# A change to a kernel

A Trainium2 kernel in raw Bass. Each change is traced through the code before it is run; then its result is given, and at the end why.

## The inputs

From the reference program:

~~~python
kernel_name = 'mk_gnn_resnorm_d2_gnn_r8_33d477'
~~~

The reference program's inputs, by name, type and shape:

~~~text
x: float32 [384, 1024]
src: int32 [6528]
dst: int32 [6528]
edge_type_5: int32 [6528]
edge_type_8: int32 [6528]
L0_gnn_edge_type_weights: float32 [4]
L0_gnn_wq: float32 [1024, 1024]
L0_gnn_bq: float32 [1024]
L0_gnn_wk: float32 [1024, 1024]
L0_gnn_bk: float32 [1024]
L0_gnn_wv: float32 [1024, 1024]
L0_gnn_bv: float32 [1024]
L0_gnn_wiq: float32 [1024, 1024]
L0_gnn_biq: float32 [1024]
L0_gnn_wik: float32 [1024, 1024]
L0_gnn_bik: float32 [1024]
L0_gnn_wiv: float32 [1024, 1024]
L0_gnn_biv: float32 [1024]
L0_gnn_wo: float32 [1024, 1024]
L0_gnn_bo: float32 [1024]
L1_gnn_weight: float32 [8, 1024, 1024]
L1_gnn_root: float32 [1024, 1024]
L1_gnn_bias: float32 [1024]
L1_gnn_w_gate: float32 [2048, 1024]
L1_gnn_b_gate: float32 [1024]
~~~

## The kernel

This version passes the check below. Parts that the changes do not touch are left out, as marked.

~~~python
import concourse.bass as bass
from concourse import mybir
from contextlib import ExitStack
F32 = mybir.dt.float32
F32R = mybir.dt.float32r
BF16 = mybir.dt.bfloat16
F16 = mybir.dt.float16
I32 = mybir.dt.int32
ALU = mybir.AluOpType
ACT = mybir.ActivationFunctionType
AX = mybir.AxisListType
P = 128
N = 384
NT = N // P
D = 1024
KT = D // P
H = 16
DH = D // H
E = 6528
EC = E // P
R = 8
EPS = 1e-5
HALF = 512
UNIT = KT * P
RING = 4
# ... lines 26 to 28 left out
U_WO = 6 * KT
U_ROOT = 7 * KT
U_REL = 8 * KT
U_GX = U_REL + R * KT
# ... lines 33 to 35 left out
WARM_UP = 20
LATE = 26
# ... lines 38 to 45 stand in the diff
PLACES = R * PAIRS
ABSENT = -1e30
SCORE_SCALE = 1.0 / (DH ** 0.5)
# ... lines 49 to 54 left out
SCORE_BEHIND = (6, 8, 10, 12, 17, 19)
NARROW = 4
EARLY = len(SCORE_BEHIND)
V_BANK = (0, 1, 4, 5, 6, 7)
def build(nc, x_nat, x_t, edges, keys_src, keys_dst, type_w, bias_f, bo, bias, b_gate, weights, out):
    ctx = ExitStack()
    with ctx:
# ... lines 62 to 64 left out
        def region(size):
            at = place[0]
            place[0] += (size + 31) // 32 * 32
            return at
        def sb(name, cols, dt, at=None, parts=P):
            size = cols * (2 if dt in (BF16, F16) else 4)
            if at is None:
                at = region(size)
            return nc.alloc_sbuf_tensor_at(name, [parts, cols], dt, offset=at)
# ... lines 74 to 76 left out
        ACTS = KT * N
        z1 = region(2 * 3 * ACTS * 4)
        z1b = z1 + 3 * ACTS * 4
        z2 = region(4 * ACTS * 4 + 6 * P * 4)
# ... lines 81 to 83 left out
        early = z1b + 2 * ACTS * 4
        erow_i = sb("erow_i", 4 * P, I32, early, EC)
# ... lines 86 to 93 stand in the diff
        logit_b = sb("logit_b", 2 * N, F32, z1b + 2 * NT * N * 4)
        prob = [sb(f"prob{i}", NT * N, F32, at) for i, at in enumerate((z1b, z1b + NT * N * 4, z1 + 4 * NT * N * 4, z1 + 5 * NT * N * 4))]
# ... lines 96 to 99 left out
        a_cnt = sb("a_cnt", R * NT * N, F32, z1)
        a_lo = sb("a_lo", R * NT * N, F32R, z1)
        x1h_hi = sb("x1h_hi", ACTS, F32R, z1b)
        x1h_lo = sb("x1h_lo", ACTS, F32R, z1b + ACTS * 4)
        rcount = sb("rcount", R * N, F32, z1b + 2 * ACTS * 4)
        u_nat = sb("u_nat", ACTS, F32, z1)
# ... lines 106 to 114 stand in the diff
        ut_hi = sb("ut_hi", ACTS, F32R, z2)
        ut_lo = sb("ut_lo", ACTS, F32R, z2 + ACTS * 4)
        result = sb("result", ACTS, F32, z2 + 2 * ACTS * 4)
        mean_hi = sb("mean_hi", 2 * N, F32R, z2 + 3 * ACTS * 4)
        mean_lo = sb("mean_lo", 2 * N, F32R, z2 + 3 * ACTS * 4 + 2 * N * 4)
        x1 = sb("x1", ACTS, F32, z2 + 3 * ACTS * 4)
# ... lines 121 to 129 left out
        mask_late = sb("mask_late", PAIRS, F32, z3)
        mask_kept = sb("mask_kept", PAIRS, F32, z3 + PAIRS * 4)
        xt_raw = sb("xt_raw", ACTS, F32, z1)
        zeros = sb("zeros", N, BF16)
        ident = sb("ident", P, F32)
        ones = sb("ones", P, F32)
# ... lines 136 to 149 stand in the diff
        counted = sb("counted", 1, I32)
        junk = sb("junk", P, F32)
        bias_col = sb("bias_col", 6 * KT, F32)
        tw = sb("tw", 4, F32)
        tw2 = sb("tw2", 4, F32)
        tw3 = sb("tw3", 4, F32)
# ... lines 156 to 163 left out
        assert place[0] <= nc.sbuf_usable_end, (place[0], nc.sbuf_usable_end)
        bank = [ctx.enter_context(nc.psum_tensor(f"bank{i}", [P, HALF], F32)) for i in range(8)]
        def sem(name):
            return ctx.enter_context(nc.semaphore(name))
        raw_loaded = [sem(f"raw_loaded{j}") for j in range(RING)]
        hi_split = sem("hi_split")
# ... lines 170 to 181 stand in the diff
        same_found = sem("same_found")
        value_made = sem("value_made")
        mask_placed = sem("mask_placed")
        late_placed = sem("late_placed")
        count_placed = sem("count_placed")
# ... lines 187 to 190 left out
        a_loaded = sem("a_loaded")
        const_made = sem("const_made")
# ... lines 193 to 197 left out
        cols_turned = sem("cols_turned")
        dve = sem("dve")
        counted_made = sem("counted_made")
        tw_act = sem("tw_act")
        tw_dve = sem("tw_dve")
# ... lines 203 to 229 left out
        ones_made = sem("ones_made")
# ... lines 231 to 234 left out
        cnt_taken = sem("cnt_taken")
        rc_made = sem("rc_made")
# ... lines 237 to 247 left out
        tanh_made = sem("tanh_made")
        z_summed = sem("z_summed")
# ... lines 250 to 266 stand in the diff
        def x1t_tile(x1t, t, half):
            return x1t[:, half * (ACTS // 2):(half + 1) * (ACTS // 2)]\
                .rearrange("p (k n) -> p k n", k=KT // 2)[:, :, t * P:(t + 1) * P]
        def score_bank(g, e):
            return bank[(2 if g < NARROW or g % 2 else 0) + e]
# ... lines 272 to 289 left out
        def _(sp):
            for c in range(XC):
                s = slice(c * ACTS // XC, (c + 1) * ACTS // XC)
                sp.dma_start(xt_raw[:, s], x_t[:, s]).then_inc(x_loaded[c], 16)
                if c == 0:
                    sp.dma_start(raw[:, 0:UNIT], weights[0]).then_inc(raw_loaded[0], 16)
            for j in range(1, RING):
                sp.dma_start(raw[:, j * UNIT:(j + 1) * UNIT], weights[j]).then_inc(raw_loaded[j], 16)
            def load(u, j):
                sp.wait_ge(lo_split, u - RING + 1)
# ... lines 300 to 318 stand in the diff
            sp.dma_start(row_bias[:, :], bias.partition_broadcast(P)).then_inc(rb_loaded, 16)
            with sp.Fori(U_REL // RING, U_GU // RING) as i:
                for j in range(RING):
                    load(i * RING + j, j)
            sp.wait_ge(u_made, 2 * NT)
            sp.dma_start(row_bias[:, :], b_gate.partition_broadcast(P)).then_inc(bg_loaded, 16)
# ... lines 325 to 327 left out
            for n in range(2 * NT):
                sp.wait_ge(out_made, n + 1)
                sp.dma_start(out[n // 2][:, n % 2 * HALF:(n % 2 + 1) * HALF],
                             result[:, n * HALF:(n + 1) * HALF]).then_inc(stored, 16)
            sp.wait_ge(stored, 16 * 2 * NT)
        @block.gpsimd
        def _(pool):
            g = nc.gpsimd
            g.memset(ident[:, :], 0.0).then_inc(const_made, 1)
            g.memset(ones[:, :], 1.0).then_inc(const_made, 1)
            g.memset(nhalf[:, :], -0.5).then_inc(const_made, 1)
            g.iota(spare_i[:, 0:1], pattern=[[0, 1]], base=P * PAIRS, channel_multiplier=1).then_inc(const_made, 1)
            g.iota(spare_i[:, 1:2], pattern=[[0, 1]], base=P * PLACES, channel_multiplier=1).then_inc(const_made, 1)
            pool.wait_ge(const_made, 5)
            g.affine_select(out=ident[:, :], in_=ident[:, :], compare_op=ALU.not_equal, fill=1.0, base=0,
                            pattern=[[-1, P]], channel_multiplier=1).then_inc(const_made, 1)
            g.affine_select(out=later[:, :], in_=ones[:, :], compare_op=ALU.is_gt, fill=0.0, base=0,
                            pattern=[[1, P]], channel_multiplier=-1).then_inc(const_made, 1)
            g.memset(nothing[:, :], 0.0).then_inc(const_made, 1)
            g.memset(absent[:, :], ABSENT).then_inc(const_made, 1)
            def split_lo(u, j):
# ... lines 349 to 372 stand in the diff
                group = group_start(EARLY_GROUPS, c)
# ... lines 374 to 380 stand in the diff
                                     mask_value[:, c:c + 1], None).then_inc(mask_sent, 16)
            def send_late(c):
                group = group_start(LATE_GROUPS, c)
                if group is not None:
                    pool.wait_ge(late_placed, group + 1)
                if c == LATE:
                    pool.wait_ge(late_cleared, 16)
# ... lines 388 to 391 left out
            def send_count(c):
                group = group_start(COUNT_GROUPS, c)
                if group is not None:
                    pool.wait_ge(count_placed, group + 1)
                if c == 0:
                    pool.wait_ge(count_cleared, 16 * R)
                else:
                    pool.wait_ge(count_sent, 16 * c)
                g.indirect_dma_start(count_table, bass.IndirectOffsetOnAxis(ap=place_at[:, EC + c:EC + c + 1], axis=0),
                                     found[:, EC + c:EC + c + 1], None, compute_op=ALU.add).then_inc(count_sent, 16)
# ... lines 402 to 408 left out
            pool.dma_start(mask[:, :], mask_image).then_inc(mask_loaded, 16)
            pool.wait_ge(late_sent, 16 * (EC - LATE))
            pool.wait_ge(unit_done, U_F2)
            pool.dma_start(mask_late[:, :], late_image).then_inc(mask_loaded, 16)
            for c in range(LATE, LATE + ALONE):
                send_count(c)
            counted_to = LATE + ALONE
            for g_ in range(PAIRED):
                pool.wait_ge(rsum, g_ + 1)
# ... lines 418 to 434 stand in the diff
                pool.wait_ge(var_made, n + 1)
                t = n % NT
# ... lines 437 to 439 left out
                g.tensor_tensor(shift[:, t:t + 1], negmean[:, t:t + 1], rstd[:, t:t + 1],
                                ALU.mult).then_inc(shift_made, 1)
# ... lines 442 to 453 left out
        def _(act):
            a = nc.scalar
            def split_hi(u, j, i):
                act.wait_ge(raw_loaded[j], 16 * (i + 1))
                s = slice(j * UNIT, (j + 1) * UNIT)
                a.activation(w_hi[:, s], raw[:, s], ACT.Copy).then_inc(hi_split, 1)
            def split_unit(u):
                if u < UNITS:
# ... lines 462 to 468 stand in the diff
                s = slice(c * ACTS // XC, (c + 1) * ACTS // XC)
                act.wait_ge(x_loaded[c], 16)
                a.activation(xt_hi[:, s], xt_raw[:, s], ACT.Copy).then_inc(x_hi, 1)
                if c == 0:
                    split_unit(0)
            for u in range(1, RING):
                split_unit(u)
            act.wait_ge(tw_dve, 1)
            a.activation(tw2[:, :], tw2[:, :], ACT.Exp).then_inc(tw_act, 1)
            act.wait_ge(tw_dve, 2)
            a.activation(tw2[:, :], tw2[:, :], ACT.Ln).then_inc(tw_act, 1)
            def split_next(first_round, j, lead=0):
                act.wait_ge(raw_loaded[j % RING], (first_round + (j - lead) // RING + 2) * 16)
                s = slice(j % RING * UNIT, (j % RING + 1) * UNIT)
                a.activation(w_hi[:, s], raw[:, s], ACT.Copy).then_inc(hi_split, 1)
            def take_tile(u, j):
# ... lines 485 to 497 stand in the diff
                split_next(2 * 2, j)
            for i in range(2):
                if i == 0:
                    act.wait_ge(mask_placed, len(EARLY_GROUPS))
                    act.wait_ge(late_placed, len(LATE_GROUPS))
                else:
                    act.wait_ge(count_placed, len(COUNT_GROUPS))
# ... lines 505 to 510 left out
            def take_v(t):
                act.wait_ge(*((v_summed, t + 1) if t < NT - 1 else (unit_done, U_WO)))
                for n in (2 * t, 2 * t + 1):
                    a.activation(v2_hi[:, n * HALF:(n + 1) * HALF], bank[V_BANK[n]][:, :], ACT.Copy).then_inc(v_hi, 1)
            def softmax(g):
                if g % NT == 0 and g >= 2 * NT:
                    act.wait_ge(p_turned, 2 * (g - NT))
                for e in range(2):
                    n = 2 * g + e
                    act.wait_ge(logit_made, n + 1)
                    a.activation(prob_tile(g, e), logit_slot(n), ACT.Exp, scale=-1.0, bias=low_at(n),
                                 accum_out=sum_at(n)).then_inc(exp_done, 1)
# ... lines 523 to 557 left out
            a.activation(ones_r[:, :], ones[:, :], ACT.Copy).then_inc(ones_made, 1)
# ... lines 559 to 565 left out
            def take_x1t(t):
                for half in range(2):
                    act.wait_ge(x1_turned, 2 * t + half + 1)
                    a.activation(x1t_tile(x1t_hi, t, half), turned(t, half), ACT.Copy).then_inc(x1t_hi_made, 1)
            def take_counts(n):
                act.wait_ge(cnt_summed, n + 1)
                r = n % R
                a.activation(rcount[:, r * N:(r + 1) * N], bank[6 + r % CNT_BANKS][:, 0:N],
                             ACT.Copy).then_inc(cnt_taken, 1)
            apply_norm(0, slice(0, D), x1, x1_made)
            take_x1t(0)
            for r in range(R // 2):
                take_counts(r)
            apply_norm(1, slice(D, 2 * D), x1, x1_made)
            take_x1t(1)
            for r in range(R // 2, R):
                take_counts(r)
            apply_norm(2, slice(2 * D, 3 * D), x1, x1_made)
            split_unit(U_ROOT + 2)
            take_x1t(2)
            split_unit(U_ROOT + RING - 1)
            a.activation(x1h_hi[:, :], x1[:, :], ACT.Copy).then_inc(x1h_hi_made, 1)
            for u in range(U_ROOT + RING, U_REL - 1):
                split_unit(u)
            act.wait_ge(counted_made, 1)
            stands = act.value_load(counted[0:1, 0:1], min_val=0, max_val=1)
            with act.If(stands == 0):
                a.activation(a_cnt[:, :], a_hi[:, :].bitcast(F32), ACT.Copy).then_inc(a_hi_made, 1)
                act.wait_ge(a_hi_made, 1)
                a.activation(a_hi[:, :], a_cnt[:, :], ACT.Copy).then_inc(a_hi_made, 1)
                for r in range(R):
                    take_counts(R + r)
            for u in range(U_REL - 1, U_REL + RING - 1):
                split_unit(u)
            def take_mean(n, k):
                act.wait_ge(mean_scaled, n + 1)
                act.wait_ge(unit_done, n + (U_REL - 1))
                b = k % 2
                a.activation(mean_hi[:, b * N:(b + 1) * N], bank[6 + b][:, 0:N],
                             ACT.Copy).then_inc(mean_hi_made, 1)
# ... lines 606 to 627 left out
        def _(v):
            d = nc.vector
            chained = [0]
            def after(ins):
                chained[0] += 1
                ins.then_inc(dve, 1)
                v.wait_ge(dve, chained[0])
# ... lines 635 to 637 left out
            d.memset(sm[:, :], 0.0).then_inc(same_found, 1)
            def first_lo(u):
                v.wait_ge(hi_split, u + 1)
                s = slice(u * UNIT, (u + 1) * UNIT)
                d.tensor_tensor(w_lo[:, s], raw[:, s], w_hi[:, s], ALU.subtract).then_inc(lo_split, 1)
            def next_lo(u):
                v.wait_ge(lo_split, u)
# ... lines 645 to 650 stand in the diff
                d.tensor_tensor(xt_lo[:, s], xt_raw[:, s], xt_hi[:, s], ALU.subtract).then_inc(x_ready, 1)
                if c == 0:
# ... lines 653 to 694 stand in the diff
                    hi, lo = t1_hi[:, u * N:(u + 1) * N], t1_lo[:, u * N:(u + 1) * N]
                else:
# ... lines 697 to 717 stand in the diff
                kind = cols[:, C_KIND:C_KIND + EC]
                after(d.tensor_scalar(mask_value[:, :], kind, 0.0, tw[:, 0:1], ALU.is_equal, ALU.mult))
                for n in range(1, 4):
                    after(d.tensor_scalar(kind_value[:, :], kind, float(n), tw[:, n:n + 1], ALU.is_equal, ALU.mult))
                    ins = d.tensor_tensor(mask_value[:, :], mask_value[:, :], kind_value[:, :], ALU.add)
                    if n < 3:
                        after(ins)
                    else:
# ... lines 726 to 748 stand in the diff
                                         ALU.is_gt, ALU.mult))
            after(d.tensor_tensor(mask[:, :], mask_kept[:, :], mask_late[:, :], ALU.add))
# ... lines 751 to 774 left out
            def take_o_lo(p):
                v.wait_ge(o_hi_made, p + 1)
                s = slice(p * N, (p + 1) * N)
                d.scalar_tensor_tensor(o_lo[:, s], bank[7][:, 0:N], bias_col[:, 5 * KT + p:5 * KT + p + 1],
                                       o_hi[:, s], ALU.add, ALU.subtract).then_inc(o_ready, 1)
# ... lines 780 to 792 left out
            logits(4)
            take_v_lo(1)
# ... lines 795 to 801 stand in the diff
                if EARLY <= g + 1 < PAIRED:
                    logits(g + 1)
                if g - TURN < PAIRED:
                    take_pt_lo(g - TURN)
                if EARLY <= g < PAIRED:
# ... lines 807 to 809 left out
            for t in range(NT):
                ins = d.tensor_tensor(x1[:, t * D:(t + 1) * D], x1[:, t * D:(t + 1) * D], row_bias[:, :],
# ... lines 812 to 827 left out
            for t in range(NT):
                if t < NT - 1:
                    v.wait_ge(wo_summed, t + 1)
                else:
                    v.wait_ge(unit_done, U_ROOT)
                for half in range(2):
                    s = slice(t * D + half * HALF, t * D + (half + 1) * HALF)
                    d.tensor_tensor(x1[:, s], bank[2 * t + half][:, :], x1[:, s], ALU.add).then_inc(res_made, 1)
                v.wait_ge(res_made, 2 * (t + 1))
                for half in range(2):
                    row_stats(t, half, x1)
                norm_stats(t)
                if t == 1:
                    take_x1t_lo(0)
            v.wait_ge(cnt_taken, R)
            after(d.tensor_reduce(most[:, :], rcount[:, :], AX.X, ALU.max))
            d.tensor_scalar(counted[:, :], most[:, :], EXACT, None, ALU.is_lt).then_inc(counted_made, 1)
            for t in range(1, NT):
                take_x1t_lo(t)
            v.wait_ge(x1h_hi_made, 1)
            d.tensor_tensor(x1h_lo[:, :], x1[:, :], x1h_hi[:, :], ALU.subtract).then_inc(x1h_ready, 1)
            v.wait_ge(counted_made, 1)
            stands = v.value_load(counted[0:1, 0:1], min_val=0, max_val=1)
            with v.If(stands == 0):
                v.wait_ge(a_hi_made, 2)
                d.tensor_tensor(a_lo[:, :], a_cnt[:, :], a_hi[:, :], ALU.subtract).then_inc(a_ready, 1)
                v.wait_ge(cnt_taken, 2 * R)
            after(d.tensor_scalar(rcount[:, :], rcount[:, :], 1.0, None, ALU.max))
            d.reciprocal(rcount[:, :], rcount[:, :]).then_inc(rc_made, 1)
            v.wait_ge(rc_made, 1)
            with v.Fori(0, R) as r:
                for k in range(KT):
                    n = r * KT + (k + 1)
                    b = k % 2
                    v.wait_ge(agg_done, n)
                    d.tensor_tensor(bank[6 + b][:, 0:N], bank[6 + b][:, 0:N], rcount[:, bass.ds(r * N, N)],
                                    ALU.mult).then_inc(mean_scaled, 1)
                    v.wait_ge(mean_hi_made, n)
                    d.tensor_tensor(mean_lo[:, b * N:(b + 1) * N], bank[6 + b][:, 0:N],
                                    mean_hi[:, b * N:(b + 1) * N], ALU.subtract).then_inc(mean_ready, 1)
            v.wait_ge(rb_loaded, 16)
            for n in range(2 * NT):
                if n // 2 < NT - 1:
                    v.wait_ge(u_summed, n // 2 + 1)
# ... lines 872 to 874 left out
                d.tensor_tensor(u_nat[:, s], bank[n][:, :], row_bias[:, (n % 2) * HALF:(n % 2 + 1) * HALF],
                                ALU.add).then_inc(u_made, 1)
# ... lines 877 to 903 left out
        def _(pe):
# ... lines 905 to 909 left out
            def f_unit(u, j, src_hi, src_lo, at, piecewise=False):
                pe.wait_ge(lo_split, u + 1)
                for k in range(KT):
# ... lines 913 to 916 left out
                    last = three(bank[j % RING][:, 0:N], w_hi[:, w], w_lo[:, w], src_hi[:, m], src_lo[:, m],
# ... lines 918 to 920 left out
            with pe.Fori(0, WARM_UP // 4):
                for _ in range(4):
# ... lines 923 to 937 stand in the diff
                    f_unit(i * RING + j, j, xt_hi, xt_lo, 0)
# ... lines 939 to 1061 left out
            def count(n, with_lo):
                r = n % R
                if n >= CNT_BANKS:
                    pe.wait_ge(cnt_taken, n - CNT_BANKS + 1)
                dst = bank[6 + r % CNT_BANKS][:, 0:N]
                for t in range(NT):
                    m = slice((r * NT + t) * N, (r * NT + t + 1) * N)
                    last = mm(dst, ones_r[:, :], a_hi[:, m], start=t == 0, stop=t == NT - 1 and not with_lo)
                if with_lo:
                    for t in range(NT):
                        m = slice((r * NT + t) * N, (r * NT + t + 1) * N)
                        last = mm(dst, ones_r[:, :], a_lo[:, m], start=False, stop=t == NT - 1)
                last.then_inc(cnt_summed, 1)
            pe.wait_ge(ones_made, 1)
            pe.wait_ge(a_loaded, 16)
            turn_x1(0)
            for r in range(R // 2):
                count(r, False)
            for t in range(NT):
                if t == 0:
                    pe.wait_ge(x1t_ready, 2)
                elif t == 1:
                    for r in range(R // 2, R):
                        count(r, False)
                    turn_x1(2)
                    pe.wait_ge(x1t_ready, 4)
                else:
                    pe.wait_ge(x1t_ready, 6)
                for k in range(2):
                    if t == 0:
                        pe.wait_ge(lo_split, U_ROOT + k + 1)
                    last = n_tile(k * UNIT, x1t_hi, x1t_lo, k * N, t, k == 0, False)
                    if t == NT - 1:
                        last.then_inc(unit_done, 1)
                if t == 0:
                    turn_x1(1)
            for k in range(2, KT - 1):
                n_unit(U_ROOT + k, x1t_hi, x1t_lo, k, False, False)
            def sum_edges(k, at, with_lo):
                dst = bank[6 + k % 2][:, 0:N]
                for s_ in range(NT):
                    s = slice(s_ * D + k * P, s_ * D + (k + 1) * P)
                    m = slice(at + s_ * N, at + (s_ + 1) * N) if isinstance(at, int) else bass.ds(at + s_ * N, N)
# ... lines 1105 to 1109 left out
            def relations(with_lo):
# ... lines 1111 to 1113 left out
                def weigh_mean(n, k):
                    pe.wait_ge(mean_ready, n + 2)
                    pe.wait_ge(lo_split, n + (U_REL + 1))
# ... lines 1117 to 1213 left out
~~~

## The check

Each version is built for the chip and then run in the instruction-level simulator with its race detector on. The run must end, and the outputs must be finite and agree with the reference within bounds. A version can fail by a data race, a semaphore race, a deadlock, NaN or inf, wrong values, a read of memory that it has not written, or a refusal by the build. The simulator fills memory that was never written with NaN and refuses most reads of bytes that still belong to an earlier tile.

## Change 1, to the kernel above

~~~diff
--- before.py
+++ after.py
@@ -38,8 +38,10 @@
 EARLY_GROUPS = ((0, 5), (5, 10), (10, 15), (15, 20), (20, LATE))
 LATE_GROUPS = ((26, 31), (31, 36), (36, 41), (41, 46), (46, EC))
 COUNT_GROUPS = EARLY_GROUPS + LATE_GROUPS
-FIND_FROM = 4
-ALONE = 10
+FIND_FROM = 3
+ALONE = 4
+BEHIND_UNITS = 2
+RELS = 16
 LATER = 256.0
 EXACT = 4096.0
 PAIRS = NT * N
@@ -86,8 +88,7 @@
         erow_h = sb("erow_h", P, I32, early + 4 * P * 4, EC)
         erow_a = sb("erow_a", P, F32, early + 5 * P * 4, EC)
         erow_k = sb("erow_k", 2 * P, I32, early + 6 * P * 4, EC)
-        erow_f = sb("erow_f", 3 * P, F32, early + 8 * P * 4, EC)
-        no_diag = sb("no_diag", P, F32, early + 11 * P * 4)
+        erow_f = sb("erow_f", 4 * P, F32, early + 8 * P * 4, EC)
         nothing = sb("nothing", PAIRS, F32, z1 + 2 * ACTS * 4)
         absent = sb("absent", PAIRS, F32, z1 + 2 * ACTS * 4 + PAIRS * 4)
         logit_a = sb("logit_a", 2 * NT * N, F32, z1)
@@ -106,9 +107,9 @@
         gated = sb("gated", ACTS, F32, z1 + ACTS * 4)
         fixed = sb("fixed", ACTS, F32, z1 + 2 * ACTS * 4)
         KEY = ACTS // P
-        key2 = [sb("key2_a", KEY * P, F32, z2), sb("key2_b", KEY * P, F32, z2 + 2 * ACTS * 4),
-                sb("key2_c", (EC - 2 * KEY) * P, F32, z2 + 4 * ACTS * 4 + 3 * P * 4)]
-        key3 = [sb("key3_a", KEY * P, F32, z2 + ACTS * 4), sb("key3_b", (EC - KEY) * P, F32, z2 + 3 * ACTS * 4)]
+        pairs = [sb("pairs_a", KEY * P, I32, z2), sb("pairs_b", KEY * P, I32, z2 + 2 * ACTS * 4),
+                 sb("pairs_c", (EC - 2 * KEY) * P, I32, z2 + 4 * ACTS * 4 + 3 * P * 4)]
+        keys = [sb("keys_a", KEY * P, F32, z2 + ACTS * 4), sb("keys_b", (EC - KEY) * P, F32, z2 + 3 * ACTS * 4)]
         t2_hi = sb("t2_hi", 2 * ACTS, F32R, z2)
         t2_lo = sb("t2_lo", 2 * ACTS, F32R, z2 + 2 * ACTS * 4)
         a_hi = sb("a_hi", R * NT * N, F32R, z2)
@@ -136,14 +137,15 @@
         ones_r = sb("ones_r", P, F32R)
         later = sb("later", P, F32)
         same = sb("same", P, F32)
-        cols = sb("cols", 3 * EC, F32)
-        C_PAIR, C_PLACE, C_KIND = (i * EC for i in range(3))
+        cols = sb("cols", 4 * EC, F32)
+        C_PAIR, C_PLACE, C_KIND, C_KEY = (i * EC for i in range(4))
         spare_i = sb("spare_i", 2, I32)
         spare = sb("spare", 2, F32)
         to_spare = sb("to_spare", 2 * EC, F32)
         found = sb("found", 2 * EC, F32)
         moved = sb("moved", 2 * EC, F32)
         place_at = sb("place_at", 2 * EC, I32)
+        diag = sb("diag", NT, F32)
         mask_value = sb("mask_value", EC, F32)
         kind_value = sb("kind_value", EC, F32)
         most = sb("most", 1, F32)
@@ -170,12 +172,14 @@
         lo_split = sem("lo_split")
         unit_done = sem("unit_done")
         x_loaded = [sem(f"x_loaded{c}") for c in range(XC)]
+        edges_loaded = sem("edges_loaded")
         small_loaded = sem("small_loaded")
         rows_made = sem("rows_made")
         rows_stored = sem("rows_stored")
-        key2_loaded = sem("key2_loaded")
-        key3_loaded = sem("key3_loaded")
-        absent_made = sem("absent_made")
+        keys_loaded = sem("keys_loaded")
+        pairs_made = sem("pairs_made")
+        diag_made = sem("diag_made")
+        diag_placed = sem("diag_placed")
         late_cleared = sem("late_cleared")
         mask_cleared = sem("mask_cleared")
         count_cleared = sem("count_cleared")
@@ -250,17 +254,27 @@
         out_made = sem("out_made")
         stored = sem("stored")
         FIRST_LO = 2
-        key_rows = nc.dram_tensor("key_rows", (2, E), F32, kind="Internal").ap()
-        mask_table = nc.dram_tensor("mask_table", (P * PAIRS + P, 1), F32, kind="Internal").ap()
+        key_row = nc.dram_tensor("key_row", (1, E), F32, kind="Internal").ap()
+        mask_memory = nc.dram_tensor("mask_table", (P * PAIRS + P, 1), F32, kind="Internal")
+        mask_table = mask_memory.ap()
+        mask_diag = bass.AP(mask_memory, 0, [[PAIRS + 1, P], [N + P, NT]])
         count_table = nc.dram_tensor("count_table", (P * PLACES + P, 1), F32, kind="Internal").ap()
         late_table = nc.dram_tensor("late_table", (P * PAIRS + P, 1), F32, kind="Internal").ap()
         late_image = late_table[0:P * PAIRS, :].rearrange("(p n) a -> p (n a)", p=P)
         mask_image = mask_table[0:P * PAIRS, :].rearrange("(p n) a -> p (n a)", p=P)
         count_image = count_table[0:P * PLACES, :].rearrange("(p n) a -> p (n a)", p=P)
-        def key2_row(c):
-            return key2[c // KEY][:, c % KEY * P:(c % KEY + 1) * P]
-        def key3_row(c):
-            return key3[min(c // KEY, 1)][:, (c if c < KEY else c - KEY) * P:(c + 1 if c < KEY else c + 1 - KEY) * P]
+        def pair_row(c):
+            return pairs[c // KEY][:, c % KEY * P:(c % KEY + 1) * P]
+        def key_at(c0, c1):
+            at = 0 if c0 < KEY else KEY
+            assert c1 <= KEY or c0 >= KEY
+            return keys[0 if c0 < KEY else 1][:, (c0 - at) * P:(c1 - at) * P]
+        def pairs_at(c0, c1):
+            k = c0 // KEY
+            assert (c1 - 1) // KEY == k
+            return pairs[k][:, (c0 - k * KEY) * P:(c1 - k * KEY) * P]
+        def key_row_of(c):
+            return key_at(c, c + 1)
         CNT_BANKS = 2
         def turned(t, half):
             return bank[2 * t + half][:, :].rearrange("p (k n) -> p k n", k=KT // 2)
@@ -300,19 +314,26 @@
                 sp.dma_start(raw[:, j * UNIT:(j + 1) * UNIT],
                              weights[bass.ds(u, 1)].rearrange("a p n -> (a p) n")).then_inc(raw_loaded[j], 16)
             sp.wait_ge(const_made, 9)
+            load(RING, 0)
+            sp.dma_start(late_image, absent[:, :]).then_inc(late_cleared, 16)
+            sp.dma_start(mask_image, absent[:, :]).then_inc(mask_cleared, 16)
             for r in range(R):
-                load(RING + r, r % RING)
+                if r % 3 == 0:
+                    load(RING + 1 + r // 3, 1 + r // 3)
                 sp.dma_start(count_image[:, r * PAIRS:(r + 1) * PAIRS], nothing[:, :]).then_inc(count_cleared, 16)
-            with sp.Fori(1 + R // RING, U_WO // RING + 1) as i:
+            with sp.Fori(2, U_WO // RING + 1) as i:
                 for j in range(RING):
                     load(i * RING + j, j)
             sp.wait_ge(score_done, PAIRED)
             sp.dma_start(x1[:, :], x_nat).then_inc(xres_loaded, 16)
             sp.wait_ge(logit_made, H * NT)
             sp.dma_start(row_bias[:, :], bo.partition_broadcast(P)).then_inc(bo_loaded, 16)
+            with sp.Fori(U_WO // RING + 1, U_ROOT // RING) as i:
+                for j in range(RING):
+                    load(i * RING + j, j)
             sp.wait_ge(count_sent, 16 * EC)
             sp.dma_start(a_hi[:, :].bitcast(F32), count_image).then_inc(a_loaded, 16)
-            with sp.Fori(U_WO // RING + 1, U_REL // RING) as i:
+            with sp.Fori(U_ROOT // RING, U_REL // RING) as i:
                 for j in range(RING):
                     load(i * RING + j, j)
             sp.wait_ge(xb_made, 1)
@@ -349,24 +370,19 @@
                 pool.wait_ge(hi_split, u + 1)
                 s = slice(j * UNIT, (j + 1) * UNIT)
                 g.tensor_tensor(w_lo[:, s], raw[:, s], w_hi[:, s], ALU.subtract).then_inc(lo_split, 1)
+            pool.wait_ge(rows_made, 1)
+            pool.dma_start(key_row[0, :].rearrange("(c p) -> c p", p=P), erow_f[:, 3 * P:4 * P]).then_inc(rows_stored, 16)
+            pool.wait_ge(rows_stored, 16)
+            at = 0
+            for row in keys:
+                pool.dma_start(row[:, :], key_row[0, at:at + row.shape[1]].partition_broadcast(P)).then_inc(keys_loaded, 16)
+                at += row.shape[1]
             pool.wait_ge(lo_split, FIRST_LO)
-            pool.wait_ge(const_made, 9)
-            pool.dma_start(late_image, absent[:, :]).then_inc(late_cleared, 16)
             for j in range(FIRST_LO, RING):
                 split_lo(j, j)
-            pool.wait_ge(rows_made, 3)
-            for k in range(2):
-                pool.dma_start(key_rows[k, :].rearrange("(c p) -> c p", p=P),
-                               erow_f[:, k * P:(k + 1) * P]).then_inc(rows_stored, 16)
-            pool.wait_ge(rows_stored, 2 * 16)
-            for k, rows, landed in ((0, key2, key2_loaded), (1, key3, key3_loaded)):
-                at = 0
-                for row in rows:
-                    pool.dma_start(row[:, :], key_rows[k, at:at + row.shape[1]].partition_broadcast(P)).then_inc(landed, 16)
-                    at += row.shape[1]
-                if k == 0:
-                    pool.wait_ge(absent_made, 1)
-                    pool.dma_start(mask_image, absent[:, :]).then_inc(mask_cleared, 16)
+            pool.wait_ge(mask_cleared, 16)
+            pool.wait_ge(diag_made, 1)
+            pool.dma_start(mask_diag, diag[:, :]).then_inc(diag_placed, 16)
             def group_start(groups, c):
                 return [a for a, _ in groups].index(c) if c in [a for a, _ in groups] else None
             def send_mask(c):
@@ -374,7 +390,7 @@
                 if group is not None:
                     pool.wait_ge(mask_placed, group + 1)
                 if c == 0:
-                    pool.wait_ge(mask_cleared, 16)
+                    pool.wait_ge(diag_placed, 16)
                 else:
                     pool.wait_ge(mask_sent, 16 * c)
                 g.indirect_dma_start(mask_table, bass.IndirectOffsetOnAxis(ap=place_at[:, c:c + 1], axis=0),
@@ -418,17 +434,15 @@
                 for e in range(2):
                     g.tensor_scalar(prob_tile(g_, e), prob_tile(g_, e), inverse_at(2 * g_ + e), 1.0, ALU.mult,
                                     ALU.mult).then_inc(prob_ready, 1)
-                if (g_ < EARLY or g_ % 2) and counted_to < EC:
+                if g_ < EARLY or g_ % 2:
                     send_count(counted_to)
                     counted_to += 1
-                if g_ == EARLY - 1:
-                    pool.wait_ge(lo_split, U_WO)
-                    for j in range(RING):
-                        split_lo(U_WO + j, j)
-            assert counted_to == EC
-            with pool.Fori(U_WO // RING + 1, U_ROOT // RING) as i:
-                for j in range(RING):
-                    split_lo(i * RING + j, j)
+            pool.wait_ge(lo_split, U_WO + RING)
+            for j in range(RING):
+                send_count(counted_to + j)
+                split_lo(U_WO + RING + j, j)
+            for c in range(counted_to + RING, EC):
+                send_count(c)
             for j in range(RING // 2):
                 split_lo(U_ROOT + j, j)
             def inv_std(n):
@@ -462,7 +476,7 @@
                     if u >= RING:
                         act.wait_ge(unit_done, u - RING + 1)
                     split_hi(u, u % RING, u // RING)
-            act.dma_start(erow_i[:, :], edges).then_inc(small_loaded, 16)
+            act.dma_start(erow_i[:, :], edges).then_inc(edges_loaded, 16)
             act.dma_start(tw[:, :], type_w.partition_broadcast(P)).then_inc(small_loaded, 16)
             act.dma_start(bias_col[:, :], bias_f).then_inc(small_loaded, 16)
             for c in range(XC):
@@ -485,13 +499,36 @@
                 act.wait_ge(unit_done, u + 1)
                 a.activation(t1_hi[:, bass.ds(u * N, N)], bank[j % RING][:, 0:N], ACT.Identity,
                              bias=bias_col[:, bass.ds(u, 1)]).then_inc(f_hi, 1)
-            act.wait_ge(small_loaded, 48)
-            with act.Fori(0, 2) as i:
+            def take_pairs(n):
+                c0, c1 = (EARLY_GROUPS, LATE_GROUPS)[n % 2][n // 2]
+                for a0, a1 in ((c0, min(c1, 2 * KEY)), (max(c0, 2 * KEY), c1)):
+                    if a0 < a1:
+                        ins = split_pairs(a0, a1)
+                ins.then_inc(pairs_made, 1)
+            def split_pairs(c0, c1):
+                if c0 < KEY < c1:
+                    a.activation(pairs_at(c0, KEY), key_at(c0, KEY), ACT.Copy, scale=1.0 / RELS)
+                    c0 = KEY
+                return a.activation(pairs_at(c0, c1), key_at(c0, c1), ACT.Copy, scale=1.0 / RELS)
+            act.wait_ge(small_loaded, 32)
+            for j in range(KT):
+                take_tile(j, j)
+                split_next(0, j)
+                if j == FIND_FROM - 1:
+                    act.wait_ge(keys_loaded, 32)
+                    take_pairs(0)
+                if j >= FIND_FROM - 1:
+                    take_pairs(j - FIND_FROM + 2)
+            with act.Fori(1, 2) as i:
                 for j in range(KT):
                     take_tile(i * KT + j, j)
                     split_next(i * 2, j)
+                    if j < 2 * len(EARLY_GROUPS) - KT + FIND_FROM - 2:
+                        take_pairs(KT - FIND_FROM + 2 + j)
             act.wait_ge(late_cleared, 16)
             act.wait_ge(mask_cleared, 16)
+            act.wait_ge(rows_stored, 16)
+            act.wait_ge(cols_turned, 4)
             act.wait_ge(count_cleared, 16 * R)
             for j in range(KT):
                 take_tile(2 * KT + j, j)
@@ -645,6 +682,21 @@
                 v.wait_ge(hi_split, u + 1)
                 s = slice(u % RING * UNIT, (u % RING + 1) * UNIT)
                 d.tensor_tensor(w_lo[:, s], raw[:, s], w_hi[:, s], ALU.subtract).then_inc(lo_split, 1)
+            v.wait_ge(edges_loaded, 16)
+            src_row, dst_row, kind_row, rel_row = (erow_i[:, i * P:(i + 1) * P] for i in range(4))
+            pair_f, place_f, kind_f, key_f = (erow_f[:, i * P:(i + 1) * P] for i in range(4))
+            after(d.tensor_scalar(erow_h[:, :], src_row, 7, None, ALU.logical_shift_right))
+            after(d.scalar_tensor_tensor(erow_a[:, :], src_row, float(PAIRS), dst_row, ALU.mult, ALU.add))
+            after(d.scalar_tensor_tensor(pair_f, erow_h[:, :], float(N - P * PAIRS), erow_a[:, :], ALU.mult, ALU.add))
+            d.scalar_tensor_tensor(key_f, pair_f, float(RELS), rel_row, ALU.mult, ALU.add).then_inc(rows_made, 1)
+            after(d.scalar_tensor_tensor(erow_a[:, :], src_row, float(PLACES), dst_row, ALU.mult, ALU.add))
+            after(d.scalar_tensor_tensor(erow_a[:, :], erow_h[:, :], float(N - P * PLACES), erow_a[:, :],
+                                         ALU.mult, ALU.add))
+            d.scalar_tensor_tensor(place_f, rel_row, float(PAIRS), erow_a[:, :],
+                                   ALU.mult, ALU.add).then_inc(rows_made, 1)
+            after(d.tensor_scalar(erow_k[:, 0:P], kind_row, 3, None, ALU.add))
+            after(d.tensor_scalar(erow_k[:, P:2 * P], erow_k[:, 0:P], 3, None, ALU.bitwise_and))
+            d.tensor_copy(kind_f, erow_k[:, P:2 * P]).then_inc(rows_made, 1)
             for c in range(XC):
                 s = slice(c * ACTS // XC, (c + 1) * ACTS // XC)
                 v.wait_ge(x_hi, c + 1)
@@ -653,42 +705,21 @@
                     first_lo(0)
             for u in range(1, FIRST_LO):
                 first_lo(u)
-            v.wait_ge(small_loaded, 48)
-            src_row, dst_row, kind_row, rel_row = (erow_i[:, i * P:(i + 1) * P] for i in range(4))
-            after(d.tensor_scalar(erow_h[:, :], src_row, 7, None, ALU.logical_shift_right))
-            after(d.scalar_tensor_tensor(erow_a[:, :], src_row, float(PAIRS), dst_row, ALU.mult, ALU.add))
-            d.scalar_tensor_tensor(erow_f[:, 0:P], erow_h[:, :], float(N - P * PAIRS), erow_a[:, :],
-                                   ALU.mult, ALU.add).then_inc(rows_made, 1)
-            v.wait_ge(rows_made, 1)
-            after(d.scalar_tensor_tensor(erow_a[:, :], src_row, float(PLACES), dst_row, ALU.mult, ALU.add))
-            after(d.scalar_tensor_tensor(erow_a[:, :], erow_h[:, :], float(N - P * PLACES), erow_a[:, :],
-                                         ALU.mult, ALU.add))
-            d.scalar_tensor_tensor(erow_f[:, P:2 * P], rel_row, float(PAIRS), erow_a[:, :],
-                                   ALU.mult, ALU.add).then_inc(rows_made, 1)
-            after(d.tensor_scalar(erow_k[:, 0:P], kind_row, 3, None, ALU.add))
-            after(d.tensor_scalar(erow_k[:, P:2 * P], erow_k[:, 0:P], 3, None, ALU.bitwise_and))
-            d.tensor_copy(erow_f[:, 2 * P:3 * P], erow_k[:, P:2 * P]).then_inc(rows_made, 1)
+            v.wait_ge(small_loaded, 32)
             after(d.tensor_scalar(tw3[:, :], tw[:, :], -1.0, None, ALU.mult))
             d.tensor_tensor(tw2[:, :], tw[:, :], tw3[:, :], ALU.min).then_inc(tw_dve, 1)
-            v.wait_ge(tw_act, 1)
-            d.tensor_scalar(tw2[:, :], tw2[:, :], 1.0, None, ALU.add).then_inc(tw_dve, 1)
-            v.wait_ge(tw_act, 2)
-            v.wait_ge(tw_dve, 2)
-            after(d.tensor_scalar(tw3[:, :], tw[:, :], 0.0, None, ALU.max))
-            after(d.tensor_tensor(tw3[:, :], tw3[:, :], tw2[:, :], ALU.add))
-            after(d.tensor_scalar(tw[:, :], tw3[:, :], 1.0 / SCORE_SCALE, None, ALU.mult))
             v.wait_ge(const_made, 9)
-            v.wait_ge(late_cleared, 16)
-            after(d.tensor_scalar(no_diag[:, :], ident[:, :], -ABSENT, ABSENT, ALU.mult, ALU.add))
-            for t in range(NT):
-                ins = d.scalar_tensor_tensor(absent[:, t * (N + P):t * (N + P) + P], ident[:, :], tw[:, 3:4],
-                                             no_diag[:, :], ALU.mult, ALU.add)
-                if t < NT - 1:
-                    after(ins)
-                else:
-                    ins.then_inc(absent_made, 1)
             after(d.tensor_scalar(same[:, :], later[:, :], LATER - 1.0, 1.0, ALU.mult, ALU.add))
             after(d.tensor_copy(spare[:, :], spare_i[:, :]))
+            def softplus():
+                v.wait_ge(tw_act, 1)
+                d.tensor_scalar(tw2[:, :], tw2[:, :], 1.0, None, ALU.add).then_inc(tw_dve, 1)
+                v.wait_ge(tw_act, 2)
+                v.wait_ge(tw_dve, 2)
+                after(d.tensor_scalar(tw3[:, :], tw[:, :], 0.0, None, ALU.max))
+                after(d.tensor_tensor(tw3[:, :], tw3[:, :], tw2[:, :], ALU.add))
+                after(d.tensor_scalar(tw[:, :], tw3[:, :], 1.0 / SCORE_SCALE, None, ALU.mult))
+                d.tensor_scalar(diag[:, :], ones[:, 0:NT], tw[:, 3:4], None, ALU.mult).then_inc(diag_made, 1)
             def take_tile(u):
                 v.wait_ge(f_hi, u + 1)
                 if u < U_F2:
@@ -697,21 +728,21 @@
                     hi, lo = (t2[:, (u - U_F2) * N:(u - U_F2 + 1) * N] for t2 in (t2_hi, t2_lo))
                 d.scalar_tensor_tensor(lo, bank[u % RING][:, 0:N], bias_col[:, u:u + 1], hi,
                                        ALU.add, ALU.subtract).then_inc(f_lo, 1)
-            def find_same(row, key, n):
+            def find_same(row, key, to, n):
                 v.wait_ge(same_found, n + 1)
                 d.scalar_tensor_tensor(junk[:, :], row, cols[:, key:key + 1], same[:, :], ALU.is_equal, ALU.mult,
-                                       accum_out=found[:, key:key + 1]).then_inc(same_found, 1)
-            def find_group(k, row, group, n, placed):
+                                       accum_out=found[:, to:to + 1]).then_inc(same_found, 1)
+            def find_group(k, row, key, group, n, placed):
                 c0, c1 = group
                 for c in range(c0, c1):
-                    find_same(row(c), k + c, n + c - c0)
+                    find_same(row(c), key + c, k + c, n + c - c0)
                 s = slice(k + c0, k + c1)
                 v.wait_ge(same_found, 1 + n + c1 - c0)
                 after(d.scalar_tensor_tensor(moved[:, s], found[:, s], LATER, to_spare[:, s], ALU.is_ge, ALU.mult))
                 d.tensor_tensor(place_at[:, s], moved[:, s], cols[:, s], ALU.add).then_inc(placed, 1)
             def columns():
-                v.wait_ge(cols_turned, 3)
-                after(d.tensor_copy(cols[:, :], bank[7][:, 0:3 * EC]))
+                v.wait_ge(cols_turned, 4)
+                after(d.tensor_copy(cols[:, :], bank[7][:, 0:4 * EC]))
                 for k in range(2):
                     after(d.tensor_scalar(to_spare[:, k * EC:(k + 1) * EC], cols[:, k * EC:(k + 1) * EC], -1.0,
                                           spare[:, k:k + 1], ALU.mult, ALU.add))
@@ -726,23 +757,24 @@
                         ins.then_inc(value_made, 1)
             finds = []
             for n in range(len(EARLY_GROUPS)):
-                finds += [(C_PAIR, key2_row, EARLY_GROUPS[n], mask_placed), (C_PAIR, key2_row, LATE_GROUPS[n], late_placed),
-                          (C_PLACE, key3_row, COUNT_GROUPS[n], count_placed)]
+                finds += [(C_PAIR, pair_row, C_PAIR, EARLY_GROUPS[n], mask_placed),
+                          (C_PAIR, pair_row, C_PAIR, LATE_GROUPS[n], late_placed),
+                          (C_PLACE, key_row_of, C_KEY, COUNT_GROUPS[n], count_placed)]
             for n in range(len(EARLY_GROUPS), len(COUNT_GROUPS)):
-                finds += [(C_PLACE, key3_row, COUNT_GROUPS[n], count_placed)]
+                finds += [(C_PLACE, key_row_of, C_KEY, COUNT_GROUPS[n], count_placed)]
             for u in range(U_V2):
                 take_tile(u)
                 next_lo(u + RING)
-                if u == 2:
+                if u == 0:
+                    softplus()
+                if u == 1:
                     columns()
                 i = u - FIND_FROM
-                if i == 0:
-                    v.wait_ge(key2_loaded, 16 * len(key2))
-                if i == 2:
-                    v.wait_ge(key3_loaded, 16 * len(key3))
                 if 0 <= i < len(finds):
-                    key, row, group, placed = finds[i]
-                    find_group(key, row, group, sum(c1 - c0 for _, _, (c0, c1), _ in finds[:i]), placed)
+                    k, row, key, group, placed = finds[i]
+                    if row is pair_row:
+                        v.wait_ge(pairs_made, i // 3 * 2 + i % 3 + 1)
+                    find_group(k, row, key, group, sum(c1 - c0 for _, _, _, (c0, c1), _ in finds[:i]), placed)
             v.wait_ge(mask_loaded, 32)
             d.scalar_tensor_tensor(mask_kept[:, :], mask_late[:, :], ABSENT / 2, mask[:, :], ALU.is_le, ALU.mult)
             after(d.scalar_tensor_tensor(mask_late[:, :], mask_late[:, :], ABSENT / 2, mask_late[:, :],
@@ -795,7 +827,10 @@
             sums(4)
             logits(5)
             sums(5)
+            for j in range(RING - 1):
+                next_lo(U_WO + j)
             take_v_lo(2)
+            next_lo(U_WO + RING - 1)
             for g in range(TURN, PAIRED + TAKE):
                 if g >= TAKE and (g - TAKE) % NT == 0:
                     take_o_lo((g - TAKE) // NT)
@@ -923,15 +958,14 @@
                     mm(bank[7][:, 0:N], zeros[:, 0:P], zeros[:, 0:N], start=True, stop=True)
             pe.wait_ge(f_lo, 1)
             f_unit(0, 0, xt_hi, xt_lo, 0, piecewise=True)
+            pe.wait_ge(rows_made, 3)
+            pe.wait_ge(const_made, 6)
+            for n in range(4):
+                nc.tensor.transpose(bank[7][:, n * EC:(n + 1) * EC], erow_f[:, n * P:(n + 1) * P],
+                                    ident[0:EC, 0:EC]).then_inc(cols_turned, 1)
             for j in range(1, KT):
                 pe.wait_ge(f_lo, j + 1)
                 f_unit(j, j, xt_hi, xt_lo, 0)
-                if j == 2:
-                    pe.wait_ge(rows_made, 3)
-                    pe.wait_ge(const_made, 6)
-                    for n in range(3):
-                        nc.tensor.transpose(bank[7][:, n * EC:(n + 1) * EC], erow_f[:, n * P:(n + 1) * P],
-                                            ident[0:EC, 0:EC]).then_inc(cols_turned, 1)
             with pe.Fori(KT // RING, 3 * KT // RING) as i:
                 for j in range(RING):
                     pe.wait_ge(f_lo, i * RING + (j + 1))
~~~

### Trace

1. Hunks in order.
- Constants: FIND_FROM 4 to 3, ALONE 10 to 4, new RELS = 16.
- SBUF: `no_diag` goes and `erow_f` grows to 4*P. `key2`/`key3` become `pairs` (I32) and `keys` (F32). `cols` gets a fourth block, and `diag` is new.
- Semaphores: `edges_loaded`, `keys_loaded`, `pairs_made`, `diag_made`, `diag_placed`.
- DRAM: one `key_row`, plus the diagonal AP `mask_diag`.
- SP: clears of `late_image` and `mask_image` move here; the load order changes around the count clears and the `a_hi` load.
- Pool: earlier key broadcast, diagonal store, fewer paired sends, and unit splits 48..51 dropped.
- ACT: `take_pairs`, plus waits on `rows_stored` and `cols_turned`.
- DVE: edge rows first, softplus moved into the tile loop, finds by key, and `next_lo` for 48..51.
- PE: four transposes right after unit 0.

2. Layout. KEY = 3072/128 = 24 and EC = 51. `keys_b` holds 27*P words from z2+3*ACTS*4 and ends at z2+4*ACTS*4+3*P*4. `pairs_c` takes the next 3*P words, which exactly ends the z2 region. `erow_f` now ends at early+12*P*4, where `no_diag` ended.

3. Arithmetic. Do pairs survive division by 16? key = pair*16 + rel with rel at most 7, so key/16 = pair + at most 7/16. Rounding and truncation both give pair. The largest key is about 147456*16 = 2.36M, below 2^24, so fp32 is exact. Closed.

4. DVE edge rows. Is `erow_a` overwritten too early, now that `v.wait_ge(rows_made, 1)` is gone? Its last reader, the `pair_f` op, is wrapped in `after(...)`, and the `key_f` op reads only `pair_f` and `rel_row`. Closed.

5. `take_pairs`. At j=2, n=0 and 1; at j=3..7, n=2..6; in the one-trip Fori, j<3 gives n=7..9, ten in all. Group (20,26) is cut at 24 by `if c0 < KEY < c1`; (46,51) is cut at 48. DVE waits `i // 3 * 2 + i % 3 + 1`: i=0 gives 1, i=1 gives 2, i=3 gives 3, i=13 gives 10. All match.

6. SP loads. `load(RING, 0)` is u=4; r=0,3,6 give u=5,6,7; `Fori(2, 13)` gives 8..51; `Fori(13, 14)` gives 52..55; `Fori(14, 16)` gives 56..63. None is missed or repeated. u=7 waits lo_split 4, made by pool's `split_lo(3, 3)`, which depends on no count clear.

7. Diagonal. Element (p,t) of `mask_diag` is p*1153 + t*512. The pair of src = dst = 128t+p is p*1152 + 384t + 128t + p, the same. Pool waits mask_cleared 16 and diag_made 1, and the first mask send waits `diag_placed`.

8. The softplus handshake. DVE before the loop issues only `d.tensor_tensor(tw2..., ALU.min).then_inc(tw_dve, 1)`, so tw_dve = 1. The second increment, `d.tensor_scalar(tw2..., 1.0, None, ALU.add).then_inc(tw_dve, 1)`, now sits inside `softplus()`. That is called in the loop under `if u == 0:`, after `take_tile(u)` and `next_lo(u + RING)`.
DVE's `take_tile(0)` starts with `v.wait_ge(f_hi, 1)`. Who raises f_hi? It is ACT's `take_tile`, whose activation ends `.then_inc(f_hi, 1)`, first issued in the new `for j in range(KT): take_tile(j, j)`.

9. Can ACT reach that loop? Its lines before it, untouched by any hunk, run: `split_unit(1..3)`, `act.wait_ge(tw_dve, 1)`, Exp raising tw_act to 1, `act.wait_ge(tw_dve, 2)`, Ln raising tw_act to 2. Only afterwards come `act.wait_ge(small_loaded, 32)` and the tile loop.
With tw_dve at 1, ACT stops at `act.wait_ge(tw_dve, 2)`. DVE stops at `v.wait_ge(f_hi, 1)`, since f_hi is still 0. The engine that would raise tw_dve waits for f_hi, and the engine that would raise f_hi waits for tw_dve.

10. Is there an escape? Another increment of tw_dve: every printed one is on DVE, one before the loop and one in `softplus`, so none is available. Another increment of f_hi: none is printed. Suppose f_hi nevertheless carried an unseen early increment. DVE would then meet `next_lo(4)`, which waits `v.wait_ge(hi_split, 5)`. ACT has made only four hi splits (units 0..3) before the Ln wait, and the fifth comes from `split_next(0, 0)`, after the Ln. So the second wait closes the same cycle on its own. The earlier code put the tw_dve 2 increment ahead of the tile loop; that order is lost here.

11. The other engines at that moment. PE can finish unit 0 and the four transposes (rows_made 3, const_made 6 are reachable). Pool splits units 2 and 3, then waits on `diag_made`, also set in `softplus`. SP gets through u=7, needing lo_split 4, and then in the Fori needs lo_split 5 for u=8, which is DVE's `next_lo(4)`. That never comes, so none of them can break the cycle.

12. Remaining places. Counts: LATE+ALONE = 30; PAIRED = 24, taken from 48 logits in pairs, gives 6+9 = 15 sends, reaching 45. Then 45..48 go in the split loop and 49, 50 after it, 51 in all. Where ACT splits units 48..51 is left out, so the order of the new `next_lo(U_WO + j)` against it cannot be closed; it lies far beyond the stop. Erow readers are guarded by `act.wait_ge(rows_stored, 16)` and `act.wait_ge(cols_turned, 4)`.

13. Weighing. The cycle between ACT's `act.wait_ge(tw_dve, 2)` and DVE's first trip through the tile loop depends on no timing and is met at the first tile. Nothing printed before it shows a race or a bad read. The forecast is a hang before any output is written.

Verdict before the run: it deadlocks (chance of passing: 3 in 100).

### Result

The version was refused by the build.

~~~text
ValueError: Your last dimension for mask_table ap.ap=[[1153, 128], [512, 3]] isn't contiguous! This results in O(n) DMAs for 1 element each. Fix or silence with `dma_start(..., allow_slow_non_contiguous=True)` or `with nc.allow_non_contiguous_dma(reason=...)`, which add [1, 1] padding
  line 1245, in kernel: build(nc, *args, out)
  line 354, in build: @block.gpsimd
  line 385, in _: pool.dma_start(mask_diag, diag[:, :]).then_inc(diag_placed, 16)
~~~

## Trying a fix

The message refuses the store through `mask_diag`. Its pattern `[[1153, 128], [512, 3]]` comes from `[[PAIRS + 1, P], [N + P, NT]]`, which change 1 added. The last dimension steps 512 words, so none of the 384 values adjoins another. A repair must put three values per partition at p*1153 + t*512 without that pattern or its silencing switch. The indexed scatter of `send_mask` already writes one word per partition, so three such scatters, chained like the mask sends, fit and leave the clears early. Their indices come from an iota. Steps 8 to 10 found a second fault behind the refusal: ACT waits for `tw_dve` 2 before its tiles, while DVE raises it after `take_tile(0)`. That add has to precede the tile loop; the rest of `softplus` may stay.

~~~diff
--- before.py
+++ after.py
@@ -147,4 +147,5 @@
         place_at = sb("place_at", 2 * EC, I32)
         diag = sb("diag", NT, F32)
+        diag_at = sb("diag_at", NT, I32)
         mask_value = sb("mask_value", EC, F32)
         kind_value = sb("kind_value", EC, F32)
@@ -258,5 +259,4 @@
         mask_memory = nc.dram_tensor("mask_table", (P * PAIRS + P, 1), F32, kind="Internal")
         mask_table = mask_memory.ap()
-        mask_diag = bass.AP(mask_memory, 0, [[PAIRS + 1, P], [N + P, NT]])
         count_table = nc.dram_tensor("count_table", (P * PLACES + P, 1), F32, kind="Internal").ap()
         late_table = nc.dram_tensor("late_table", (P * PAIRS + P, 1), F32, kind="Internal").ap()
@@ -367,4 +367,5 @@
             g.memset(nothing[:, :], 0.0).then_inc(const_made, 1)
             g.memset(absent[:, :], ABSENT).then_inc(const_made, 1)
+            g.iota(diag_at[:, :], pattern=[[N + P, NT]], base=0, channel_multiplier=PAIRS + 1).then_inc(diag_made, 1)
             def split_lo(u, j):
                 pool.wait_ge(hi_split, u + 1)
@@ -382,6 +383,10 @@
                 split_lo(j, j)
             pool.wait_ge(mask_cleared, 16)
-            pool.wait_ge(diag_made, 1)
-            pool.dma_start(mask_diag, diag[:, :]).then_inc(diag_placed, 16)
+            pool.wait_ge(diag_made, 2)
+            for t in range(NT):
+                if t > 0:
+                    pool.wait_ge(diag_placed, 16 * t)
+                g.indirect_dma_start(mask_table, bass.IndirectOffsetOnAxis(ap=diag_at[:, t:t + 1], axis=0),
+                                     diag[:, t:t + 1], None).then_inc(diag_placed, 16)
             def group_start(groups, c):
                 return [a for a, _ in groups].index(c) if c in [a for a, _ in groups] else None
@@ -391,5 +396,5 @@
                     pool.wait_ge(mask_placed, group + 1)
                 if c == 0:
-                    pool.wait_ge(diag_placed, 16)
+                    pool.wait_ge(diag_placed, 16 * NT)
                 else:
                     pool.wait_ge(mask_sent, 16 * c)
@@ -712,7 +717,7 @@
             after(d.tensor_scalar(same[:, :], later[:, :], LATER - 1.0, 1.0, ALU.mult, ALU.add))
             after(d.tensor_copy(spare[:, :], spare_i[:, :]))
+            v.wait_ge(tw_act, 1)
+            d.tensor_scalar(tw2[:, :], tw2[:, :], 1.0, None, ALU.add).then_inc(tw_dve, 1)
             def softplus():
-                v.wait_ge(tw_act, 1)
-                d.tensor_scalar(tw2[:, :], tw2[:, :], 1.0, None, ALU.add).then_inc(tw_dve, 1)
                 v.wait_ge(tw_act, 2)
                 v.wait_ge(tw_dve, 2)
~~~

The scatters use the call form that the mask sends use, and their indices equal the pair numbers of step 7. `diag_made` 2 counts both the iota and the DVE product, and the first mask send waits for 48. ACT can raise `tw_act` to 1 without a tile, so the cycle is gone. Risks are 32 more bytes of SBUF per partition, the left-out split of units 48 to 51, and overlaps of the early regions that the refusal hid. Chance of passing: 72 in 100.

The patched version passed the check.

The run confirms that the scatters build and that the pair of faults is gone, without a chip run. No run isolates the `tw_dve` hunk. The refused pattern is gone, but the 384 one-word writes stay, so for the cost that the message names the patch only quiets the check. "A repair must" do without the switch is too strict: the message itself offers `allow_slow_non_contiguous=True`, which would have kept the single store. Waiting between scatters to distinct words adds order that their addresses do not need. "That add has to precede the tile loop" is too strong: ACT's Ln could instead follow its first tile and fifth hi split.

## Why change 1 failed

In a raw Bass kernel like this one, the builder refuses a plain `dma_start` whose access pattern ends in a dimension with a step above 1, unless the call or a surrounding `with nc.allow_non_contiguous_dma(...)` allows it, as its message states. The Trainium skill's DMA page agrees on the cost: a strided last dimension lowers to one descriptor per element. Before the change, the diagonal was written into `absent`, and whole rows were stored. For the second fault, no engine may wait for a value that another raises only after work that the waiting engine does behind that wait; the add used to precede the tile loop.

The trace in hindsight. Step 7 worked out the right addresses and so had both steps on the page, but tested only which elements they reach. It assumed that a correct address makes a legal DMA operand. The last step in `[N + P, NT]`, which is not 1, showed the problem before the run. Step 13 then ranked a hang first, although a refused operand leaves no program that could hang.

Steps 8 and 9 hold: the hang is a separate fault, which the refusal kept from being run. The patched version does not have it, since the second increment of `tw_dve` again comes before DVE's first tile.

Step 1's "fewer paired sends" is false: the paired loop made 15 count sends before the change (36 up to 51) and makes 15 after it (30 up to 45). What fell is `ALONE`, from 10 to 4, and the last six sends now follow the paired loop. This has no bearing on the refusal.

To carry over. When a change to a raw Bass kernel adds a hand-built access pattern to a `dma_start`, check the step of its last dimension as well as the addresses: if it is above 1 and the dimension counts more than one element, this builder refuses the DMA unless the call or a surrounding block allows it. Do this before ranking any run-time fault.
